# A change to a kernel

A Trainium2 kernel in Tile for eight cores. Each change is traced through the code before it is run; then its result is given, and at the end why.

## The inputs

From the reference program:

~~~python
kernel_name = 'mk_seq_postln_d2_jaxref_r4_42e2cf'
~~~

The reference program's inputs, by name, type and shape, before any split over the cores:

~~~text
L0_attn_x: bfloat16 [2, 1024, 512]
L0_attn_wq: bfloat16 [512, 512]
L0_attn_wk: bfloat16 [512, 128]
L0_attn_wv: bfloat16 [512, 128]
L0_attn_wo: bfloat16 [512, 512]
L0_ffn_w_fc: bfloat16 [2048, 512]
L0_ffn_w_proj: bfloat16 [512, 2048]
L1_attn_Wqk: bfloat16 [512, 512]
L1_attn_bqk: bfloat16 [512]
L1_attn_Wv: bfloat16 [512, 512]
L1_attn_bv: bfloat16 [512]
L1_attn_Wu: bfloat16 [512, 512]
L1_attn_bu: bfloat16 [512]
L1_attn_Wo: bfloat16 [512, 512]
L1_attn_bo: bfloat16 [512]
L1_attn_ln_g: bfloat16 [512]
L1_attn_ln_b: bfloat16 [512]
L1_ffn_gate_w: bfloat16 [16, 512]
L1_ffn_w_gate_up: bfloat16 [16, 512, 704]
L1_ffn_w_down: bfloat16 [16, 352, 512]
L1_ffn_shared_gate_up: bfloat16 [512, 1408]
L1_ffn_shared_down: bfloat16 [704, 512]
~~~

## The kernel

This version passes the check below. Parts that the changes do not touch are left out, as marked.

~~~python
import functools
from contextlib import ExitStack
import ml_dtypes
import numpy as np
import concourse.bass as bass
import concourse.tile as tile
from concourse import mybir
from concourse.libnrt import PhysicalAddress, get_dma_mask_from_physical, logical_to_physical_core_id
from concourse.kernels.custom_comms.mesh import tile_mesh_allgather_device
from concourse.kernels.custom_comms.operand import DstId, remote_transfer
BF = mybir.dt.bfloat16
F32 = mybir.dt.float32
ALU = mybir.AluOpType
ACT = mybir.ActivationFunctionType
AX = mybir.AxisListType
GROUPS = [list(range(8))]
CAP = 64
def input_shard_spec():
    return {}
def _tables():
    pos = (np.arange(8)[None, :] * 128 + np.arange(128)[:, None]).astype(np.float64)
    freq = (10000.0 ** (-(np.arange(8, dtype=np.float32) * np.float32(2.0 / 16)))).astype(np.float32)
    ph = pos[:, :, None].astype(np.float32) * freq[None, None, :]
    c, s = np.cos(ph.astype(np.float64)), np.sin(ph.astype(np.float64))
    cc = np.repeat(c, 2, axis=-1)
    ss = np.stack([-s, s], axis=-1).reshape(128, 8, 16)
    return np.stack([cc, ss], axis=1).astype(np.float32)
def _links(s, d, engine):
    out, se = [], s // 2
    lane = engine % 8
    if s // 4 != d // 4:
        lane = engine & 3 | (engine & 8) >> 1
        out.append((se, 3, lane))
        se ^= 3
    if se != d // 2:
        out.append((se, 1, lane))
    return out
# ... lines 38 to 45 left out
            def load(e):
                keys = [(s, e)] + _links(s, d, e)
                return sum(k in taken for k in keys), e
# ... lines 49 to 53 left out
def _cores(phys, node):
    logical = [logical_to_physical_core_id(g, node, trn_type="TRN2") for g in range(128)]
    first = logical.index(phys) // 8 * 8
    return tuple(logical[first:first + 8])
def push(tc, cc, i, pieces, only=None, waits=()):
    for arm in tc.SwitchCoreId([mybir.EngineType.Pool], n=512):
        rank, me = arm.logical % 8, arm.pa.phys
        cores = _cores(me, arm.node_id_4 & 1)
        masks = _engines(None if only is None else cores[only] % 8)
        for n, one in enumerate(pieces if isinstance(pieces, list) else [pieces]):
            sends = []
            for r, core in enumerate(cores):
                if only is None or r == only:
                    a, b = one(rank, r)
                    mask = masks[me % 8, core % 8]
                    assert mask & ~get_dma_mask_from_physical(me, core) == 0
                    pa = PhysicalAddress.from_phys(core)
                    sends.append(remote_transfer(dst_ids=[DstId(rid=pa.rid, pnc=pa.pnc)], dma_engine_mask=mask,
                                                 remote_sem=cc.sems[i + n].sem, src=a, dst=b))
            cc.remote_dma_fused(sends)
        if rank == only:
            for j in waits:
                cc.wait_inc(cc.sems[j], 16, acquire=[cc.shared_outs[j]])
def exchange(tc, dst, pieces):
    with tc.collective(replica_groups=GROUPS, shared_outs=[dst], sems=1) as cc:
        push(tc, cc, 0, pieces)
        cc.wait_inc(cc.sems[0], 8, acquire=[dst])
def _slow_path(tc, ins, out, cst_d, tab_d):
# ... lines 82 to 87 left out
    const = pp.tile([128, 640], BF, name="s_const")
    nc.sync.dma_start(out=const[:], in_=cst_d[:, 0:640])
    ident, ones, row0 = const[:, 0:128], const[:, 128:256], const[:, 512:640]
    X = pp.tile([128, 16, 512], F32, name="s_X")
    mh = pp.tile([128, 1], F32, name="s_mh")
    nc.gpsimd.memset(mh[:], -0.5)
    def mm():
        return ps.tile([128, 512], F32, name="s_mm")
    def trans(src, n=4, name="s_tT"):
        o = tp.tile([128, n, 128], BF, name=name)
        for c in range(0, n, 4):
            p = ps.tile([128, 4, 128], BF, name="s_tp")
            m = min(4, n - c)
            for k in range(m):
                nc.tensor.transpose(p[:, k, :], src[:, (c + k) * 128:(c + k + 1) * 128], ident)
            nc.vector.tensor_copy(out=o[:, c:c + m, :], in_=p[:, 0:m, :])
        return o
    def norm(dst, src, eps, n=1):
        st = tp.tile([128, 4, 6], F32, name="s_st")
        mv = tp.tile([128, 2], F32, name="s_mv")
        r = tp.tile([128, 1], F32, name="s_r")
        for i in range(n):
            nc.vector.bn_stats(out=st[:, i, :], in_=src[:, i * 512:(i + 1) * 512])
        nc.vector.bn_aggr(out=mv[:], in_=st[:, 0:n, :].rearrange("p a b -> p (a b)"))
        nc.vector.tensor_scalar(out=r[:], in0=mv[:, 1:2], scalar1=1.0, scalar2=eps, op0=ALU.mult, op1=ALU.add)
        nc.gpsimd.tensor_tensor(out=r[:], in0=r[:], in1=mh[:], op=ALU.pow)
        nc.vector.tensor_scalar(out=dst, in0=src, scalar1=mv[:, 0:1], scalar2=r[:], op0=ALU.subtract, op1=ALU.mult)
    def weight(pool, key, cols):
        w = pool.tile([128, 4, cols], BF, name="s_" + key)
        nc.sync.dma_start(out=w[:], in_=ins[key][:, :].rearrange("(k p) c -> p k c", p=128))
        return w
    def mul4(xT, W, c0=0, c1=512, bias=None):
        p = mm()
        if bias is not None:
            nc.tensor.matmul(p[:, 0:c1 - c0], lhsT=row0, rhs=bias, start=True, stop=False)
        for k in range(4):
            nc.tensor.matmul(p[:, 0:c1 - c0], lhsT=xT[:, k, :], rhs=W[:, k, c0:c1], start=(k == 0 and bias is None), stop=(k == 3))
        return p
    with ExitStack() as st:
# ... lines 127 to 129 left out
        xin = ap.tile([128, 16, 512], BF, name="s_xin")
        tabs = ap.tile([128, 2, 8, 16], F32, name="s_tabs")
# ... lines 132 to 136 left out
        q, kk, A = [ap.tile([128, 16, 512], BF, name="s_" + n) for n in ("q", "kk", "A")]
        v = ap.tile([128, 16, 128], BF, name="s_v")
        neg = ap.tile([128, 512], BF, name="s_neg")
        nc.gpsimd.memset(neg[:], 0.0)
        nc.gpsimd.affine_select(out=neg[:, 384:512], in_=neg[:, 384:512], compare_op=ALU.is_ge, fill=-1e30, base=0, pattern=[[-1, 128]], channel_multiplier=1)
        def rope(dst, src, t, heads):
            t1 = a2.tile([128, heads, 16], F32, name="s_r1")
            t2 = a2.tile([128, heads, 8, 2], F32, name="s_r2")
            s3 = src.rearrange("p (h d) -> p h d", d=16)
            s4 = src.rearrange("p (h i two) -> p h i two", two=2, i=8)
            nc.vector.tensor_tensor(out=t1[:], in0=s3, in1=tabs[:, 0, t % 8, :].unsqueeze(1).broadcast_to([128, heads, 16]), op=ALU.mult)
            for a in range(2):
                sn = tabs[:, 1, t % 8, :].rearrange("p (i two) -> p i two", two=2)[:, :, a]
                nc.vector.tensor_tensor(out=t2[:, :, :, a], in0=s4[:, :, :, 1 - a], in1=sn.unsqueeze(1).broadcast_to([128, heads, 8]), op=ALU.mult)
            nc.vector.tensor_tensor(out=dst, in0=t1[:], in1=t2[:].rearrange("p h i two -> p h (i two)"), op=ALU.add)
        for t in range(16):
            xT = trans(xin[:, t, :])
            rope(q[:, t, :].rearrange("p (h d) -> p h d", d=16), mul4(xT, wq)[:], t, 32)
            kr = a2.tile([128, 8, 1, 16], BF, name="s_kr")
# ... lines 156 to 158 left out
        vv = ap.tile([128, 16, 512], BF, name="s_vv")
# ... lines 160 to 162 left out
        with tc.For_i(0, 512, 16) as h:
            hT = []
            for i, src in enumerate((q, kk)):
                o = ap.tile([16, 16, 128], BF, name="s_hT%d" % i)
                for c in range(4):
                    p = ps.tile([128, 4, 128], BF, name="s_tp")
# ... lines 169 to 172 left out
            for t in range(16):
                b, i = t // 8, t % 8
                n = (i + 1) * 128
                S = pss.tile([128, 1024], F32, name="s_S")
# ... lines 177 to 182 left out
                mx = a2.tile([128, 2], F32, name="s_mx")
                nc.vector.tensor_reduce(out=mx[:, 0:1], in_=S[:, 0:n], axis=AX.X, op=ALU.max)
                nc.vector.tensor_scalar(out=mx[:, 0:1], in0=mx[:, 0:1], scalar1=-0.25, scalar2=None, op0=ALU.mult)
                P = a2.tile([128, 1024], BF, name="s_P")
                nc.scalar.activation(P[:, 0:n], S[:, 0:n], ACT.Exp, scale=0.25, bias=mx[:, 0:1], accum_out=mx[:, 1:2])
                PT = trans(P, i + 1, "s_PT%d" % (i // 4))
                acc = ps.tile([128, 16], F32, name="s_mm")
# ... lines 190 to 193 left out
        for t in range(16):
            p = mul4(trans(A[:, t, :]), wo)
            s = tp.tile([128, 512], F32, name="s_s")
            nc.vector.tensor_tensor(out=s[:], in0=p[:], in1=xin[:, t, :], op=ALU.add)
            norm(X[:, t, :], s[:], 1e-5)
    with ExitStack() as st:
        ap = st.enter_context(tc.sbuf_pool(name="s_ffn", bufs=1))
        w = [ap.tile([128, 16, 512], BF, name="s_w%d" % i) for i in range(2)]
        nc.sync.dma_start(out=w[0][:], in_=ins["L0_ffn_w_fc"][:, :].rearrange("(a p) d -> p a d", p=128))
        nc.sync.dma_start(out=w[1][:].rearrange("p (a f) d -> p a (f d)", f=4), in_=ins["L0_ffn_w_proj"][:, :].rearrange("(a p) d -> p a d", p=128))
        wab = ap.tile([128, 2], F32, name="s_wab")
        of = ap.tile([128, 128], F32, name="s_of")
# ... lines 206 to 210 left out
        gam = ap.tile([128, 2], F32, name="s_gam")
        thr = ap.tile([128, 2, 2], F32, name="s_thr")
# ... lines 213 to 215 left out
        wfT = ap.tile([128, 4, 2048], BF, name="s_wfT")
        wpT = ap.tile([128, 16, 512], BF, name="s_wpT")
        for i in range(2):
            for a in range(16):
                lo, hi = [tp.tile([128, 512], BF, name="s_" + n) for n in ("lo", "hi")]
                nc.vector.tensor_scalar(out=hi[:], in0=w[i][:, a, :], scalar1=thr[:, 0, i:i + 1], scalar2=None, op0=ALU.is_gt)
                nc.vector.tensor_scalar(out=lo[:], in0=w[i][:, a, :], scalar1=thr[:, 1, i:i + 1], scalar2=None, op0=ALU.is_lt)
                nc.vector.tensor_tensor(out=hi[:], in0=hi[:], in1=lo[:], op=ALU.subtract)
                p = ps.tile([128, 4, 128], BF, name="s_tp")
                for k in range(4):
# ... lines 226 to 230 left out
        with tc.For_i(0, 16, 1) as t:
            Xt = X[:, bass.ds(t, 1), :].rearrange("p a d -> p (a d)")
            xn = tp.tile([128, 512], BF, name="s_xn")
            norm(xn[:], Xt, 1e-6)
            xT = trans(xn)
            h = ap.tile([128, 2048], F32, name="s_h")
            for c in range(4):
                nc.scalar.activation(h[:, c * 512:(c + 1) * 512], mul4(xT, wfT, c * 512, (c + 1) * 512)[:], ACT.Gelu, scale=gam[:, 0:1])
            hn = ap.tile([128, 2048], BF, name="s_hn")
            norm(hn[:], h[:], 1e-6, 4)
# ... lines 241 to 244 left out
            s = tp.tile([128, 512], F32, name="s_s")
            nc.vector.scalar_tensor_tensor(out=s[:], in0=p[:], scalar=gam[:, 1:2], in1=Xt, op0=ALU.mult, op1=ALU.add)
            norm(Xt, s[:], 1e-5)
    with ExitStack() as st:
        ap = st.enter_context(tc.sbuf_pool(name="s_lin", bufs=1))
        wq, wv, wu, wo = [weight(ap, "L1_attn_" + k, 512) for k in ("Wqk", "Wv", "Wu", "Wo")]
        brow = ap.tile([128, 4, 512], BF, name="s_brow")
# ... lines 252 to 254 left out
        lng = ap.tile([128, 512], BF, name="s_lng")
        lnb = ap.tile([128, 512], BF, name="s_lnb")
        nc.sync.dma_start(out=lng[:], in_=ins["L1_attn_ln_g"][:].partition_broadcast(128))
        nc.sync.dma_start(out=lnb[:], in_=ins["L1_attn_ln_b"][:].partition_broadcast(128))
        q = ap.tile([128, 16, 512], BF, name="s_q2")
        u = ap.tile([128, 16, 512], BF, name="s_u2")
        kv = ap.tile([128, 2, 512], F32, name="s_kv")
        kvb = ap.tile([128, 2, 4, 128], BF, name="s_kvb")
        nc.vector.memset(kv[:], 0.0)
        nc.vector.memset(kvb[:], 0.0)
        def silu(dst, p):
            nc.scalar.activation(dst, p[:], ACT.Silu)
        for b in range(2):
            with tc.For_i(b * 8, b * 8 + 8, 1) as t:
                xh = tp.tile([128, 512], BF, name="s_xn")
                nc.vector.tensor_copy(out=xh[:], in_=X[:, bass.ds(t, 1), :].rearrange("p a d -> p (a d)"))
                xT = trans(xh)
                p = mul4(xT, wq, bias=brow[:, 0, :])
                e = tp.tile([128, 512], F32, name="s_s")
                nc.vector.tensor_scalar(out=e[:], in0=p[:], scalar1=0.0, scalar2=None, op0=ALU.min)
                nc.scalar.activation(e[:], e[:], ACT.Exp)
                qt = tp.tile([128, 512], BF, name="s_qt")
                nc.vector.scalar_tensor_tensor(out=qt[:], in0=e[:], scalar=-1.0, in1=p[:], op0=ALU.add, op1=ALU.max)
                nc.vector.tensor_copy(out=q[:, bass.ds(t, 1), :].rearrange("p a d -> p (a d)"), in_=qt[:])
                vt = tp.tile([128, 512], BF, name="s_vt")
                silu(vt[:], mul4(xT, wv, bias=brow[:, 1, :]))
                silu(u[:, bass.ds(t, 1), :].rearrange("p a d -> p (a d)"), mul4(xT, wu, bias=brow[:, 2, :]))
                p = mm()
                for j in range(4):
# ... lines 284 to 288 left out
            with tc.For_i(b * 8, b * 8 + 8, 1) as t:
                qt = tp.tile([128, 512], BF, name="s_qt")
# ... lines 291 to 295 left out
                o = tp.tile([128, 512], F32, name="s_o")
# ... lines 297 to 299 left out
                oh = tp.tile([128, 512], BF, name="s_xn")
                nc.vector.tensor_tensor(out=oh[:], in0=o[:], in1=u[:, bass.ds(t, 1), :].rearrange("p a d -> p (a d)"), op=ALU.mult)
                p = mul4(trans(oh), wo, bias=brow[:, 3, :])
                Xt = X[:, bass.ds(t, 1), :].rearrange("p a d -> p (a d)")
                s = tp.tile([128, 512], F32, name="s_s")
                nc.vector.tensor_tensor(out=s[:], in0=p[:], in1=Xt, op=ALU.add)
                norm(Xt, s[:], 1e-5)
    with ExitStack() as st:
        ap = st.enter_context(tc.sbuf_pool(name="s_moe", bufs=1))
        gw = ap.tile([16, 512], BF, name="s_gw")
        nc.sync.dma_start(out=gw[:], in_=ins["L1_ffn_gate_w"][:, :])
        gT = ap.tile([128, 4, 16], BF, name="s_gT")
        p = ps.tile([128, 4, 128], BF, name="s_tp")
# ... lines 313 to 316 left out
        sdn = ap.tile([128, 6, 512], BF, name="s_sdn")
        nc.sync.dma_start(out=sdn[:, 0:5, :], in_=ins["L1_ffn_shared_down"][0:640, :].rearrange("(k p) c -> p k c", p=128))
        nc.sync.dma_start(out=sdn[0:64, 5, :], in_=ins["L1_ffn_shared_down"][640:704, :])
        xTs = ap.tile([128, 16, 4, 128], BF, name="s_xTs")
        cw = ap.tile([128, 16, 16], F32, name="s_cw")
        def swiglu(h, xT, W, inter, n):
            for c0 in range(0, inter, n):
                g, up = mul4(xT, W, c0, c0 + n), mul4(xT, W, inter + c0, inter + c0 + n)
                s = tp.tile([128, 512], F32, name="s_s")
                nc.scalar.activation(s[:, 0:n], g[:, 0:n], ACT.Silu)
                nc.vector.tensor_tensor(out=h[:, c0:c0 + n], in0=s[:, 0:n], in1=up[:, 0:n], op=ALU.mult)
        for t in range(16):
            xh = tp.tile([128, 512], BF, name="s_xn")
            xl = tp.tile([128, 512], BF, name="s_xl")
            nc.vector.tensor_copy(out=xh[:], in_=X[:, t, :])
            nc.vector.tensor_tensor(out=xl[:], in0=X[:, t, :], in1=xh[:], op=ALU.subtract)
            xT, xlT = trans(xh), trans(xl, name="s_tL")
            nc.scalar.copy(out=xTs[:, t, :, :], in_=xT[:])
# ... lines 335 to 338 left out
            lg = tp.tile([128, 16], F32, name="s_lg")
            nc.vector.tensor_copy(out=lg[:], in_=p[:, 0:16])
            mx = tp.tile([128, 8], F32, name="s_mx8")
            nc.vector.max(out=mx[:], in_=lg[:])
            z = tp.tile([128, 2], F32, name="s_z")
            nc.vector.tensor_scalar(out=z[:, 0:1], in0=mx[:, 0:1], scalar1=-1.0, scalar2=None, op0=ALU.mult)
            ex = tp.tile([128, 16], F32, name="s_ex")
            nc.scalar.activation(ex[:], lg[:], ACT.Exp, bias=z[:, 0:1], accum_out=z[:, 1:2])
            nc.vector.reciprocal(out=z[:, 1:2], in_=z[:, 1:2])
            nc.vector.tensor_scalar(out=lg[:], in0=lg[:], scalar1=mx[:, 1:2], scalar2=None, op0=ALU.is_ge)
            nc.vector.scalar_tensor_tensor(out=cw[:, t, :], in0=ex[:], scalar=z[:, 1:2], in1=lg[:], op0=ALU.mult, op1=ALU.mult)
            h = tp.tile([128, 768], BF, name="s_hs")
# ... lines 351 to 358 left out
        with tc.For_i(0, 16, 1) as e:
            gu = ap.tile([128, 4, 704], BF, name="s_gu")
            dn = ap.tile([128, 3, 512], BF, name="s_dn")
# ... lines 362 to 364 left out
            for t in range(16):
                h = tp.tile([128, 384], BF, name="s_he")
# ... lines 367 to 374 left out
        for t in range(16):
            ob = tp.tile([128, 512], BF, name="s_ob")
# ... lines 377 to 379 left out
def kernel(tc, ins, outs):
# ... lines 381 to 403 left out
    def ev(i=None):
        cnt[0] += 1
        return (nc.vector.tensor_copy, nc.scalar.copy)[cnt[0] % 2 if i is None else i % 2]
    egu = [ep.tile([128, 4, 704], BF, name="egu%d" % i) for i in range(2)]
    edn = [ep.tile([128, 3, 512], BF, name="edn%d" % i) for i in range(2)]
    with ExitStack() as a_es:
# ... lines 410 to 416 left out
        const = cp.tile([128, 900], BF, name="const")
        nc.scalar.dma_start(out=const[:], in_=cst_d[:, :])
        xin = ap.tile([128, 16, 512], BF, name="xin", tag="xin")
        def load_x(c):
            nc.sync.dma_start(out=xin[:, c * 4:(c + 1) * 4, :],
                              in_=x[c // 2, c % 2 * 512:(c % 2 + 1) * 512, :].rearrange("(t p) d -> p t d", p=128))
        load_x(0)
        pid = nc.sync.partition_id()
        wqkv = ap.tile([128, 4, 96], BF, name="wqkv")
# ... lines 426 to 429 left out
        wf = ap.tile([128, 2, 1024], BF, name="wf")
# ... lines 431 to 445 left out
        tabs = ap.tile([128, 2, 8, 16], F32, name="tabs")
        nc.scalar.dma_start(out=tabs[:], in_=tab_d[:, :, :, :])
        xown = lp.tile([128, 2, 512], BF, name="xown")
        for b in range(2):
            nc.sync.dma_start(out=xown[:, b, :], in_=x[b, bass.ds(pid * 128, 128), :])
        def load_w(key):
            t = wp.tile([128, 4, 512], BF, name="w_" + key)
            nc.sync.dma_start(out=t[:], in_=ins[key][:, :].rearrange("(k p) c -> p k c", p=128))
            return t
# ... lines 455 to 459 left out
        brow = wp.tile([128, 4, 512], BF, name="brow")
        lng = wp.tile([128, 512], BF, name="lng")
        lnb = wp.tile([128, 512], BF, name="lnb")
        nc.sync.dma_start(out=lng[:], in_=ins["L1_attn_ln_g"][:].partition_broadcast(128))
        nc.sync.dma_start(out=lnb[:], in_=ins["L1_attn_ln_b"][:].partition_broadcast(128))
        gw = wp.tile([16, 512], BF, name="gw")
        nc.sync.dma_start(out=gw[:], in_=ins["L1_ffn_gate_w"][:, :])
        sgu = wp.tile([128, 4 * 1408 + 64], BF, name="sgu")
# ... lines 468 to 470 left out
        sdn = wp.tile([128, 6, 512], BF, name="sdn")
# ... lines 472 to 478 left out
        mhalf = cp.tile([128, 1], F32, name="mhalf")
        QT = ap.tile([128, 16, 4, 32], BF, name="QT")
        KT = ap.tile([128, 16, 4, 32], BF, name="KT")
        V = ap.tile([128, 16, 17], BF, name="V")
        KTm = ap.tile([128, 4, 2048], BF, name="KTm")
# ... lines 484 to 492 left out
        QTt = ap.tile([128, 2048], BF, name="QTt")
        wab = ap.tile([128, 2], F32, name="wab")
        def front(g):
            act = g < 2
            xT = sp.tile([128, 4, 512], BF, name="xT", bufs=2)
            for tp in range(2):
                t0 = g * 4 + tp * 2
                ps = ps_mm.tile([128, 4, 256], BF, name="mm")
# ... lines 501 to 505 left out
            pq = ps_mm.tile([128, 4, 96], F32, name="mm")
# ... lines 507 to 510 left out
            t1 = sp.tile([128, 4, 80], F32, name="rt1", bufs=2)
            t2 = sp.tile([128, 4, 80], F32, name="rt2", bufs=2)
# ... lines 513 to 524 left out
            kr = sp.tile([128, 4, 1, 16], BF, name="kr")
# ... lines 526 to 531 left out
            pk, pq2 = [ps_mm.tile([128, 512], BF, name="mm") for _ in range(2)]
# ... lines 533 to 540 left out
            for jp in range(2):
                sm = ps_mm.tile([128, 2, 4, 64], F32, name="mm")
# ... lines 543 to 550 left out
            pk = ps_mm.tile([128, 512], BF, name="mm")
# ... lines 552 to 555 left out
        fronts = [front(g) for g in range(4)]
        def pin(ins):
            return tc.keep_in_program_order(ins)
        def drain(gen):
            for _ in gen:
                pass
        zok = lp.tile([128, 4], F32, name="zok")
        def attention(works):
            asend = [lp.tile([128, 8, 64], BF, name="asend%d" % b) for b in range(2)]
            steps = [(b, c, kt, hp) for b in range(2) for c in range(2) for kt in range(4 * c + 4) for hp in range(2)]
            sts, accs, pTs = {}, {}, {}
            def scores(n):
                b, c, kt, hp = steps[n]
                drain(fronts[2 * b + c])
                lo = max(0, kt - 4 * c) * 128
                q0, kk = b * 1024 + c * 512, b * 1024 + kt * 128
                st = sts[n] = ps_st.tile([128, 2, 512], F32, name="st")
                for i in range(2):
                    nc.tensor.matmul(st[:, i, lo:512], lhsT=KTm[:, hp * 2 + i, kk:kk + 128], rhs=QTt[:, q0 + lo:q0 + 512], start=True, stop=True)
            def expo(n):
                b, c, kt, hp = steps[n]
                lo = max(0, kt - 4 * c) * 128
                st, pT = sts.pop(n), pt_pool.tile([128, 2, 512], BF, name="pT")
                pTs[n] = pT
                nc.scalar.activation(pT[:, :, lo:512], st[:, :, lo:512], ACT.Exp, scale=0.25)
                if kt >= 4 * c:
                    nc.gpsimd.affine_select(out=pT[:, :, lo:lo + 128], in_=pT[:, :, lo:lo + 128], compare_op=ALU.is_ge,
                                            fill=0.0, base=0, pattern=[[0, 2], [1, 128]], channel_multiplier=-1)
            def values(n):
                b, c, kt, hp = steps[n]
                first = (b, c) not in accs
                if first:
                    accs[b, c] = ps_acc.tile([128, 4, 4, 17], F32, name="acc")
# ... lines 589 to 596 left out
                rz = sp.tile([128, 4, 4, 1], F32, name="rz")
# ... lines 598 to 600 left out
                zj = sp.tile([128, 16], F32, name="zj")
# ... lines 602 to 618 left out
        wall = wlp.tile([128, 8, 2052], BF, name="wall")
        gam = cp.tile([128, 2], F32, name="gam")
        onesf = cp.tile([128, 128], F32, name="onesf")
        nc.gpsimd.memset(onesf[:], 1.0)
        wsall = ap.tile([1, 8, 2], F32, name="wsall")
        arecv = [lp.tile([128, 8, 64], BF, name="arecv%d" % b) for b in range(2)]
        def ternary():
            junk = ap.tile([128, 1024], BF, name="junk")
# ... lines 627 to 629 left out
            pw = ps_mm.tile([128, 2], F32, name="mm")
            nc.tensor.matmul(pw[:], lhsT=onesf[:], rhs=wab[:], start=True, stop=True)
            wsum = ap.tile([1, 2], F32, name="wsum")
# ... lines 633 to 636 left out
            pw2 = ps_mm.tile([128, 16], F32, name="mm")
            nc.tensor.matmul(pw2[:], lhsT=onesf[0:1, :], rhs=wsall[:].rearrange("p r f -> p (r f)"), start=True, stop=True)
            tc.keep_in_program_order(nc.vector.tensor_reduce(out=gam[:], in_=pw2[:].rearrange("p (r f) -> p f r", f=2), axis=AX.X, op=ALU.add))
            thr = ap.tile([128, 2, 2], F32, name="thr")
            nc.vector.tensor_scalar(out=gam[:], in0=gam[:], scalar1=1.0 / (2048 * 512), scalar2=None, op0=ALU.mult)
# ... lines 642 to 644 left out
            for i in range(2):
                thi = ap.tile([128, 1024], BF, name="thi")
                tlo = ap.tile([128, 1024], BF, name="tlo")
                nc.vector.tensor_scalar(out=thi[:], in0=wf[:, i, :], scalar1=thr[:, 0, i:i + 1], scalar2=None, op0=ALU.is_gt)
                nc.vector.tensor_scalar(out=tlo[:], in0=wf[:, i, :], scalar1=thr[:, 1, i:i + 1], scalar2=None, op0=ALU.is_lt)
                nc.vector.tensor_tensor(out=wf[:, i, :], in0=thi[:], in1=tlo[:], op=ALU.subtract)
                yield
            ps = ps_mm.tile([128, 4, 256], BF, name="mm")
# ... lines 653 to 657 left out
            ps = ps_mm.tile([128, 2, 512], BF, name="mm")
# ... lines 659 to 663 left out
            pc = ps_mm.tile([128, 4], F32, name="mm")
# ... lines 665 to 670 left out
        def spread_():
            cc.remote_dma_broadcast_einops(wall[:], wtT[:], remote_sem=cc.sems[1], repeat="R p f -> S p R f", local_sem=cc.sems[4])
            yield
        spread = spread_()
        def later():
            gens = (fronts[1], fronts[2], tern, fronts[3])
            for g in "1122322322322443434434":
                next(gens[int(g) - 1], None)
                yield
        wtT = ap.tile([128, 2052], BF, name="wtT")
# ... lines 681 to 689 left out
        P = {"mm": ps_mm}
        def rpow(o, var, mul, add):
            nc.vector.tensor_scalar(out=o, in0=var, scalar1=mul, scalar2=add, op0=ALU.mult, op1=ALU.add)
            nc.gpsimd.tensor_tensor(out=o, in0=o, in1=mhalf[:], op=ALU.pow)
        def mm():
            return P["mm"].tile([128, 512], F32, name="mm")
        def mmT():
            return P["mm"].tile([128, 4, 128], BF, name="mm")
        def mean_var(src, n=1):
            st6 = lp.tile([128, 2, 6], F32, name="st6", bufs=4)
            mv = lp.tile([128, 2], F32, name="mv", bufs=4)
            for i in range(n):
                nc.vector.bn_stats(out=st6[:, i, :], in_=src[:, i * (512 // n):(i + 1) * (512 // n)])
            nc.vector.bn_aggr(out=mv[:], in_=st6[:, 0:n, :].rearrange('p a b -> p (a b)'))
            return mv
        def transposed(src, o, i=0):
            ps = mmT()
            for k in range(4):
                nc.tensor.transpose(ps[:, k, :], src[:, k * 128:(k + 1) * 128], ident)
            ev(i)(out=o, in_=ps[:])
        def bias(bi, row):
            p = mm()
            nc.tensor.matmul(p[:], lhsT=row, rhs=brow[:, bi, :], start=True, stop=False)
            return p
        def proj(p, xT, W):
            for k in range(4):
                nc.tensor.matmul(p[:], lhsT=xT[:, k, :], rhs=W[:, k, :], start=False, stop=(k == 3))
        def affine(o, src, mv, r):
            nmr = f2.tile([128, 1], F32, name="nmr")
            nc.vector.scalar_tensor_tensor(out=nmr[:], in0=mv[:, 0:1], scalar=-1.0, in1=r[:], op0=ALU.mult, op1=ALU.mult)
            nc.scalar.activation(o, src, ACT.Identity, scale=r[:], bias=nmr[:])
        x3h, x3l, ug, ulb, masks, wr, sel, pout = [[None, None] for _ in range(8)]
        def chain(b):
            aT = lp.tile([128, 4, 128], BF, name="aT")
# ... lines 724 to 732 left out
            r1 = lp.tile([128, 2], F32, name="ar1", bufs=2)
# ... lines 734 to 736 left out
            xn = lp.tile([128, 512], BF, name="axn")
            nc.vector.tensor_scalar(out=xn[:], in0=s1[:], scalar1=mv[:, 0:1], scalar2=r1[:, 1:2], op0=ALU.subtract, op1=ALU.mult)
            xnT = lp.tile([128, 4, 128], BF, name="xnT", bufs=2)
            transposed(xn[:], xnT[:])
            x1 = lp.tile([128, 512], F32, name="x1_%d" % b)
            nc.vector.tensor_scalar(out=x1[:], in0=s1[:], scalar1=mv[:, 0:1], scalar2=r1[:, 0:1], op0=ALU.subtract, op1=ALU.mult)
            yield
            def fc(q):
                ph = P["mm"].tile([128, 4, 128], F32, name="mm")
                for j in range(4):
                    f = q * 4 + j
                    for k in range(4):
                        c0 = k * 256 + (f % 2) * 128
                        nc.tensor.matmul(ph[:, j, :], lhsT=wall[:, f // 2, c0:c0 + 128], rhs=xnT[:, k, :], start=(k == 0), stop=(k == 3))
                return ph[:]
            hh = fp.tile([128, 32, 128], BF, name="hh%d" % b, tag=("xg", "hh1")[b])
            hT, h2 = hh[:, 0:16, :], hh[:, 16:32, :]
            for q in range(4):
                nc.scalar.activation(hT[:, q * 4:q * 4 + 4, :], fc(q), ACT.Gelu, scale=gam[:, 0:1])
                nc.vector.tensor_tensor(out=h2[:, q * 4:q * 4 + 4, :], in0=hT[:, q * 4:q * 4 + 4, :], in1=hT[:, q * 4:q * 4 + 4, :], op=ALU.mult)
                yield
            py = mm()
            pst = ps_g.tile([128, 2], F32, name="gu")
# ... lines 760 to 767 left out
            sm = f2.tile([128, 4], F32, name="sm")
            nc.vector.tensor_scalar(out=sm[:, 2:3], in0=pst[:, 0:1], scalar1=-1.0 / 2048, scalar2=None, op0=ALU.mult)
            nc.vector.tensor_scalar(out=sm[:, 0:2], in0=pst[:], scalar1=1.0 / 2048, scalar2=None, op0=ALU.mult)
            vv = f2.tile([128, 1], F32, name="vv")
            nc.vector.scalar_tensor_tensor(out=vv[:], in0=sm[:, 2:3], scalar=sm[:, 0:1], in1=sm[:, 1:2], op0=ALU.mult, op1=ALU.add)
            rpow(vv[:], vv[:], 1.0, 1e-6)
            t = f2.tile([128, 512], F32, name="s1", tag="s1")
# ... lines 775 to 778 left out
            r = f2.tile([128, 1], F32, name="r2")
            rpow(r[:], mv[:, 1:2], 1.0, 1e-5)
            x2h = fp.tile([128, 512], BF, name="x2h%d" % b)
            nc.vector.tensor_scalar(out=x2h[:], in0=t[:], scalar1=mv[:, 0:1], scalar2=r[:], op0=ALU.subtract, op1=ALU.mult)
            x2 = f2.tile([128, 512], F32, name="x2f")
            affine(x2[:], t[:], mv, r)
            pq, pv = bias(0, row0), bias(1, row0)
            yield
            x2T = f2.tile([128, 4, 128], BF, name="x2T", tag="xnT")
            transposed(x2h[:], x2T[:])
            proj(pq, x2T, Wqk)
            t = f2.tile([128, 512], F32, name="el", tag="s1")
            nc.vector.tensor_scalar(out=t[:], in0=pq[:], scalar1=0.0, scalar2=None, op0=ALU.min)
            nc.scalar.activation(t[:], t[:], ACT.Exp)
            q = f2.tile([128, 512], BF, name="q", tag="q")
# ... lines 794 to 796 left out
            t = f2.tile([128, 512], F32, name="el", tag="s1")
            nc.scalar.activation(t[:], pv[:], ACT.Tanh, scale=0.5)
            v = f2.tile([128, 512], BF, name="v", tag="v")
            nc.vector.scalar_tensor_tensor(out=v[:], in0=t[:], scalar=1.0, in1=pv[:], op0=ALU.add, op1=ALU.mult)
            yield
            pkv = P["mm"].tile([128, 4, 32], F32, name="mm")
# ... lines 803 to 810 left out
            x2l = fp.tile([128, 512], BF, name="x2l%d" % b)
            pin(nc.vector.tensor_tensor(out=x2l[:], in0=x2[:], in1=x2h[:], op=ALU.subtract))
            pu = bias(2, row0)
            proj(pu, x2T, Wu)
            t = f2.tile([128, 512], F32, name="el", tag="s1")
            nc.scalar.activation(t[:], pu[:], ACT.Tanh, scale=0.5)
            u = f2.tile([128, 512], BF, name="u", tag="o")
            nc.vector.scalar_tensor_tensor(out=u[:], in0=t[:], scalar=1.0, in1=pu[:], op0=ALU.add, op1=ALU.mult)
            ug[b] = fp.tile([128, 512], BF, name="ug%d" % b)
            ulb[b] = fp.tile([128, 512], BF, name="ul%d" % b)
# ... lines 821 to 823 left out
            qT = f2.tile([128, 4, 128], BF, name="qT", tag="xnT")
            transposed(q[:], qT[:], 1)
            yield
            pin(cc2.wait_inc(cc2.sems[b], 8, acquire=[kva[b][:]]))
            pks = P["mm"].tile([128, 4, 32], F32, name="mm")
            for r in range(8):
# ... lines 830 to 834 left out
            po = P["mm"].tile([128, 4, 128], F32, name="mm")
# ... lines 836 to 839 left out
            r = f2.tile([128, 1], F32, name="r2")
            rpow(r[:], mv[:, 1:2], 1.0, 1e-5)
            o = f2.tile([128, 512], BF, name="o", tag="o")
            ow = f2.tile([128, 512], F32, name="ow", tag="s1")
            nc.vector.scalar_tensor_tensor(out=ow[:], in0=pof, scalar=mv[:, 0:1], in1=ug[b][:], op0=ALU.subtract, op1=ALU.mult)
            nc.vector.scalar_tensor_tensor(out=o[:], in0=ow[:], scalar=r[:], in1=ulb[b][:], op0=ALU.mult, op1=ALU.add)
            p = bias(3, row2)
            for x_ in (x2h, x2l):
                nc.tensor.matmul(p[:], lhsT=ident2, rhs=x_[:], start=False, stop=False)
            yield
            oT = f2.tile([128, 4, 128], BF, name="oT", tag="tT")
# ... lines 851 to 855 left out
            r = f2.tile([128, 1], F32, name="r2")
            rpow(r[:], mv[:, 1:2], 1.0, 4e-5)
            x3h[b] = fp.tile([128, 512], BF, name="x3h_%d" % b)
            x3 = f2.tile([128, 512], F32, name="x3f", tag="s1")
            if b == 0:
                affine(x3h[b][:], s[:], mv, r)
            else:
                nc.vector.tensor_scalar(out=x3h[b][:], in0=s[:], scalar1=mv[:, 0:1], scalar2=r[:], op0=ALU.subtract, op1=ALU.mult)
            affine(x3[:], s[:], mv, r)
            x3l[b] = fp.tile([128, 512], BF, name="x3l_%d" % b)
            nc.vector.tensor_tensor(out=x3l[b][:], in0=x3[:], in1=x3h[b][:], op=ALU.subtract)
            yield
            transposed(x3h[b], x3T[:, :, b * 128:(b + 1) * 128], 1)
            transposed(x3l[b], x3Tl[:, :, b * 128:(b + 1) * 128], 1)
            pl = P["mm"].tile([128, 16], F32, name="mm")
            for i, src in enumerate((x3T, x3Tl)):
                for k in range(4):
                    nc.tensor.matmul(pl[:], lhsT=src[:, k, b * 128:(b + 1) * 128], rhs=gwT[:, k, :], start=(i + k == 0), stop=(i == 1 and k == 3))
            lg = f2.tile([128, 16], F32, name="lg")
            nc.vector.tensor_copy(out=lg[:], in_=pl[:])
            mx = f2.tile([128, 8], F32, name="mx")
            nc.vector.max(out=mx[:], in_=lg[:])
            mk = fp.tile([128, 16], BF, name="mk%d" % b)
            nc.vector.tensor_scalar(out=mk[:], in0=lg[:], scalar1=mx[:, 1:2], scalar2=None, op0=ALU.is_ge)
            masks[b] = mk
            nm = f2.tile([128, 1], F32, name="nm")
            nc.vector.tensor_scalar(out=nm[:], in0=mx[:, 0:1], scalar1=-1.0, scalar2=None, op0=ALU.mult)
            ex = f2.tile([128, 16], F32, name="ex")
            z = f2.tile([128, 1], F32, name="z")
            nc.scalar.activation(ex[:], lg[:], ACT.Exp, bias=nm[:], accum_out=z[:])
            pp = P["mm"].tile([128, 16], F32, name="mm")
            nc.tensor.matmul(pp[:], lhsT=tri, rhs=mk[:], start=True, stop=(b == 0))
            if b == 1:
                nc.tensor.matmul(pp[:], lhsT=ones, rhs=masks[0][:], start=False, stop=True)
            posm = f2.tile([128, 16], BF, name="posm")
            nc.vector.tensor_tensor(out=posm[:], in0=pp[:], in1=mk[:], op=ALU.mult)
            yield
            sel[b] = fp.tile([128, CAP, 16], BF, name="sel%d" % b)
            pin(nc.vector.tensor_tensor(out=sel[b][:], in0=iotax[:], in1=posm[:].unsqueeze(1).broadcast_to([128, CAP, 16]), op=ALU.is_equal))
            yield
            nc.vector.tensor_reduce(out=bad[:, b:b + 1], in_=posm[:], axis=AX.X, op=ALU.max)
            nc.vector.reciprocal(out=z[:], in_=z[:])
            wr[b] = fp.tile([128, 16], BF, name="wr%d" % b)
            nc.vector.scalar_tensor_tensor(out=wr[b][:], in0=ex[:], scalar=z[:], in1=mk[:], op0=ALU.mult, op1=ALU.mult)
            yield
        def weights(b):
            sw = f2.tile([128, 16, CAP], BF, name="selw", tag="x2f")
            pin(nc.vector.tensor_tensor(out=sw[:].rearrange("p e c -> p c e"), in0=sel[b][:], in1=wr[b][:].unsqueeze(1).broadcast_to([128, CAP, 16]), op=ALU.mult))
            yield
            ps = P["mm"].tile([128, 8, 128], BF, name="mm")
            for r in range(8):
                nc.tensor.transpose(ps[:, r, :], sw[:, 2 * r:2 * r + 2, :].rearrange("p a c -> p (a c)"), ident)
            ev(b)(out=selT[:, :, b * 128:(b + 1) * 128], in_=ps[:])
            yield
        def shared(b):
            for c in range(0, 6, 2):
                pool, tag = ((ps_g, "gu"), (ps_o, "po1"), (ps_g, "gu"))[c // 2] if b == 0 else (P["mm"], "mm")
                p = pool.tile([128, 2, 2, 128], F32, name=tag)
                for i in range(2):
                    for a in range(2):
                        for k in range(4):
                            c0 = k * 1408 + a * 704 + (c + i) * 128
                            nc.tensor.matmul(p[:, a, i, :], lhsT=sgu[:, c0:c0 + 128], rhs=x3T[:, k, b * 128:(b + 1) * 128], start=(k == 0), stop=(k == 3))
                t = f2.tile([128, 2, 128], F32, name="ssil", tag="ssil")
                nc.scalar.activation(t[:], p[:, 0, :, :], ACT.Tanh, scale=0.5)
                nc.vector.scalar_tensor_tensor(out=t[:], in0=t[:], scalar=1.0, in1=p[:, 0, :, :], op0=ALU.add, op1=ALU.mult)
                nc.vector.scalar_tensor_tensor(out=hs[:, c:c + 2, b * 128:(b + 1) * 128], in0=t[:], scalar=0.5, in1=p[:, 1, :, :], op0=ALU.mult, op1=ALU.mult)
                yield
            yield
            pout[b] = ps_o.tile([128, 512], F32, name="po%d" % b)
            for c in range(6):
                kk = 128 if c < 5 else 64
                mo = nc.tensor.matmul(pout[b][:], lhsT=hs[0:kk, c, b * 128:(b + 1) * 128], rhs=sdn[0:kk, c, :], start=(c == 0), stop=False)
                if b == 1 and c == 0:
                    pin(mo)
            for i, x_ in enumerate((x3h[b], x3l[b])):
                nc.tensor.matmul(pout[b][:], lhsT=ident, rhs=x_[:], start=False, stop=(i == 1))
            yield
        iotax = lp.tile([128, CAP, 16], BF, name="iotax")
        nc.gpsimd.tensor_copy(out=iotax[:], in_=iota1.unsqueeze(2).broadcast_to([128, CAP, 16]))
        gwT = lp.tile([128, 4, 16], BF, name="gwT")
        cs = lp.tile([128, 512], F32, name="cs")
        chains = [chain(0), chain(1)]
        def mid():
            yield
            next(spread)
            yield
            pg = P["mm"].tile([128, 4, 16], BF, name="mm")
            for k in range(4):
                nc.tensor.transpose(pg[:, k, :], gw[:, k * 128:(k + 1) * 128], ident[0:16, 0:16])
            nc.vector.tensor_copy(out=gwT[:], in_=pg[:])
            for _ in range(6):
                yield
            pin(cc.wait_inc(cc.sems[2], 8, acquire=[arecv[0][:]]))
            for _ in range(4):
                yield
                next(chains[0])
            yield
        attention((later(), mid()))
        pin(cc.wait_inc(cc.sems[4], nc.gpsimd.remote_dma_broadcast_local_sem_inc, acquire_for_writing=[wtT[:]], block_collective=True))
        pin(cc.wait_inc(cc.sems[1], 16, acquire=[wall[:]]))
        cc.wait_inc(cc.sems[3], 8, acquire=[arecv[1][:]])
        cc_es.close()
    fp = es.enter_context(tc.sbuf_pool(name="ffn", bufs=1))
    f2 = es.enter_context(tc.sbuf_pool(name="ffn2", bufs=2))
    ps_mm = P["mm"] = es.enter_context(tc.psum_pool(name="ps_mm2", bufs=5))
    ps_o = es.enter_context(tc.psum_pool(name="ps_o", bufs=1))
    ps_g = es.enter_context(tc.psum_pool(name="ps_g", bufs=1))
    x3T = fp.tile([128, 4, 256], BF, name="x3T")
    x3Tl = fp.tile([128, 4, 256], BF, name="x3Tl")
    kvp = fp.tile([128, 2, 4, 32], BF, name="kvp")
    kva = [fp.tile([128, 8, 128], BF, name="kva%d" % b, tag="kva%d" % b) for b in range(2)]
    kvbd = fp.tile([128, 8, 128], BF, name="kvbd")
    hs = fp.tile([128, 6, 256], BF, name="hs")
    bad = fp.tile([128, 4], F32, name="bad")
    with tc.collective(replica_groups=GROUPS, shared_outs=[kva[0][:], kva[1][:]], sems=2) as cc2:
        for c in "01010101":
            next(chains[int(c)], None)
        cf = f2.tile([128, 4], F32, name="cf")
        nc.vector.tensor_reduce(out=cf[:], in_=wall[:, :, 2048:2052].rearrange("p r o -> p o r"), axis=AX.X, op=ALU.add)
        chl = f2.tile([128, 2, 4], BF, name="chl")
        nc.vector.tensor_copy(out=chl[:, 0, :], in_=cf[:])
        nc.vector.tensor_tensor(out=chl[:, 1, :], in0=cf[:], in1=chl[:, 0, :], op=ALU.subtract)
        cd = f2.tile([128, 2, 4, 128], BF, name="cd", tag="x2f")
        for i in range(2):
            nc.vector.tensor_tensor(out=cd[:, i], in0=ident.unsqueeze(1).broadcast_to([128, 4, 128]), in1=chl[:, i, :].unsqueeze(2).broadcast_to([128, 4, 128]), op=ALU.mult)
        next(chains[0])
        pcs = mm()
        for i in range(2):
            nc.tensor.matmul(pcs[:], lhsT=ones, rhs=cd[:, i].rearrange("p a b -> p (a b)"), start=(i == 0), stop=(i == 1))
        nc.vector.tensor_copy(out=cs[:], in_=pcs[:])
        next(chains[0])
        gens = {"0": chains[0], "1": chains[1], "e": shared(0)}
        for c in "1" + "0" + "11111" + "1" + "001011" + "00" + "11" + "00" + "11" + "01" + "01" + "0" + "e" + "0" + "1" + "e" + "1" + "e" + "01" + "ee":
            next(gens[c], None)
        for g in gens.values():
            drain(g)
    wl_es.close()
    ep2 = es.enter_context(tc.sbuf_pool(name="exp2", bufs=1, side="right"))
    selT = fp.tile([128, 8, 256], BF, name="selT")
    xg = ep2.tile([128, 2, 8, 4, CAP], BF, name="xg")
    rx = ep2.tile([128, 2, 8, 4, CAP], BF, name="rx")
    ys = ep2.tile([128, 2, 4, 512], BF, name="ys")
    ry = ep2.tile([128, 8, 2, 256], BF, name="ry")
    with tc.collective(replica_groups=GROUPS, shared_outs=[rx[:, 0], rx[:, 1]], sems=2) as cc:
        for i in range(2):
            for k in range(4):
                p = mm()
                for b in range(2):
                    nc.tensor.matmul(p[:], lhsT=x3h[b][:, k * 128:(k + 1) * 128], rhs=sel[b][:].rearrange("p c (r i) -> p i r c", i=2)[:, i],
                                     start=(b == 0), stop=(b == 1))
                ev(k)(out=xg[:, i, :, k, :], in_=p[:].rearrange("p (a c) -> p a c", c=CAP))
            push(tc, cc, i, lambda rank, r: (xg[:, i, r, :, :].rearrange("p k c -> p (k c)"), rx[:, i, rank, :, :].rearrange("p k c -> p (k c)")))
        for i in range(2):
            cc.wait_inc(cc.sems[i], 8, acquire=[rx[:, i]])
    shared1 = shared(1)
    wts = [weights(b) for b in range(2)]
    next(wts[0])
    for _ in range(3):
        next(shared1)
    next(wts[1])
    eh = fp.tile([128, 2, 3, 512], BF, name="eh", tag="xg")
    with tc.collective(replica_groups=GROUPS, shared_outs=[ry[0:64], ry[64:128, :, 0, :], ry[64:128, :, 1, :]], sems=3) as cc:
        for i in range(2):
            for c in range(3):
                m = 128 if c < 2 else 96
                p = [mm() for _ in range(2)]
                for a in range(2):
                    for k in range(4):
                        c0 = a * 352 + c * 128
                        nc.tensor.matmul(p[a][0:m, :], lhsT=egu[i][:, k, c0:c0 + m], rhs=rx[:, i, :, k, :], start=(k == 0), stop=(k == 3))
                s = f2.tile([128, 512], F32, name="esil", tag="s1")
                nc.scalar.activation(s[0:m, :], p[0][0:m, :], ACT.Silu)
                nc.vector.tensor_tensor(out=eh[0:m, i, c, :], in0=s[0:m, :], in1=p[1][0:m, :], op=ALU.mult)
            if i == 0:
                drain(wts[0])
                drain(wts[1])
            for hf in range(1 + i):
                n = 512 // (1 + i)
                for g in range(4):
                    py = mm()
                    for c in range(3):
                        m = 128 if c < 2 else 96
                        nc.tensor.matmul(py[:, 0:n], lhsT=eh[0:m, i, c, g * 128:(g + 1) * 128], rhs=edn[i][0:m, c, hf * n:hf * n + n], start=(c == 0), stop=(c == 2))
                    ev(g)(out=ys[:, i, g, hf * n:hf * n + n], in_=py[:, 0:n])
                push(tc, cc, i + hf, lambda rank, r: (ys[r % 2 * 64:r % 2 * 64 + 64, i, r // 2, hf * n:hf * n + n],
                                                      ry[64:128, rank, hf, :] if i else ry[0:64, rank, :, :].rearrange("p h c -> p (h c)")))
        drain(shared1)
        pin(cc.wait_inc(cc.sems[0], 8, acquire=[ry[0:64]]))
        for hf in range(2):
            pin(cc.wait_inc(cc.sems[1 + hf], 8, acquire=[ry[64:128, :, hf, :]]))
            for b in range(2):
                for r in range(8):
                    nc.tensor.matmul(pout[b][:, hf * 256:hf * 256 + 256], lhsT=selT[:, r, b * 128:(b + 1) * 128], rhs=ry[:, r, hf, :],
                                     start=False, stop=(r == 7), skip_group_check=True)
    nc.vector.tensor_scalar(out=bad[:, 0:2], in0=bad[:, 0:2], scalar1=CAP + 0.5, scalar2=None, op0=ALU.is_gt)
    nc.vector.tensor_reduce(out=bad[:, 2:3], in_=zok[:], axis=AX.X, op=ALU.add)
    nc.vector.tensor_scalar(out=bad[:, 2:3], in0=bad[:, 2:3], scalar1=63.5, scalar2=None, op0=ALU.is_lt)
    nc.vector.tensor_reduce(out=bad[:, 3:4], in_=bad[:, 0:3], axis=AX.X, op=ALU.max)
    oa = [fp.tile([128, 8, 520], BF, name="oa%d" % b, tag=("hh1", "xg")[b]) for b in range(2)]
    nc.vector.memset(oa[0][:, :, 512:520], 0.0)
    with tc.collective(replica_groups=GROUPS, shared_outs=[oa[0][:], oa[1][:]], sems=2) as cc:
        mvs, rs = [], []
        for b in range(2):
            mvs.append(mean_var(pout[b], 2))
            rs.append(f2.tile([128, 1], F32, name="r2"))
            rpow(rs[b][:], mvs[b][:, 1:2], 1.0, 1e-5)
        obs = [f2.tile([128, 520], BF, name="ob") for _ in range(2)]
        for b in range(2):
            nc.vector.tensor_copy(out=obs[b][:, 512:520], in_=bad[:, 3:4].broadcast_to([128, 8]))
        obi = nc.vector.tensor_scalar(out=obs[0][:, 0:512], in0=pout[0][:], scalar1=mvs[0][:, 0:1], scalar2=rs[0][:], op0=ALU.subtract, op1=ALU.mult)
        affine(obs[1][:, 0:512], pout[1][:], mvs[1], rs[1])
        push(tc, cc, 0, [lambda rank, r, b=b: (obs[b][:], oa[b][:, rank, :]) for b in range(2)], only=0, waits=(0, 1))
    with tc.If(pid == 0):
        for b in range(2):
            nc.sync.dma_start(out=out[b, :, :].rearrange("(r p) d -> p r d", p=128), in_=oa[b][:, :, 0:512])
    tc.keep_in_program_order(obi)
    tc.keep_in_program_order(nc.vector.tensor_reduce(out=bad[:, 0:1], in_=oa[0][:, :, 512], axis=AX.X, op=ALU.max))
    pf = ps_mm.tile([128, 512], F32, name="mm")
    nc.tensor.matmul(pf[0:1, 0:1], lhsT=bad[:, 0:1], rhs=onesf[:, 0:1], start=True, stop=True)
    flag = cp.tile([1, 1], mybir.dt.int32, name="flag")
    nc.vector.tensor_copy(out=flag[:], in_=pf[0:1, 0:1])
    redo = nc.values_load(flag[0:1, 0:1], min_val=0, max_val=1024)
    es.close()
    with tc.If(redo > 0):
        _slow_path(tc, ins, out, cst_d, tab_d)
~~~

## The check

Each version is built for the chip and then run in the instruction-level simulator with its race detector on. The run must end, and the outputs must be finite and agree with the reference within bounds. A version can fail by a data race, a semaphore race, a deadlock, NaN or inf, wrong values, a read of memory that it has not written, or a refusal by the build. The simulator fills memory that was never written with NaN and refuses most reads of bytes that still belong to an earlier tile. Tile gives a tile its slot at its first write; tiles of one tag take their slots in the order in which the code first writes them, while other ready work may be reordered; a deadlock over slots is found when the kernel is built.

## Change 1, to the kernel above

~~~diff
--- before.py
+++ after.py
@@ -1063,13 +1063,14 @@
         obs = [f2.tile([128, 520], BF, name="ob") for _ in range(2)]
         for b in range(2):
             nc.vector.tensor_copy(out=obs[b][:, 512:520], in_=bad[:, 3:4].broadcast_to([128, 8]))
-        obi = nc.vector.tensor_scalar(out=obs[0][:, 0:512], in0=pout[0][:], scalar1=mvs[0][:, 0:1], scalar2=rs[0][:], op0=ALU.subtract, op1=ALU.mult)
-        affine(obs[1][:, 0:512], pout[1][:], mvs[1], rs[1])
+        nc.vector.tensor_scalar(out=obs[0][:, 0:512], in0=pout[0][:], scalar1=mvs[0][:, 0:1], scalar2=rs[0][:], op0=ALU.subtract, op1=ALU.mult)
+        nmr = f2.tile([128, 1], F32, name="nmr")
+        pin(nc.vector.scalar_tensor_tensor(out=nmr[:], in0=mvs[1][:, 0:1], scalar=-1.0, in1=rs[1][:], op0=ALU.mult, op1=ALU.mult))
+        nc.scalar.activation(obs[1][:, 0:512], pout[1][:], ACT.Identity, scale=rs[1][:], bias=nmr[:])
         push(tc, cc, 0, [lambda rank, r, b=b: (obs[b][:], oa[b][:, rank, :]) for b in range(2)], only=0, waits=(0, 1))
     with tc.If(pid == 0):
         for b in range(2):
             nc.sync.dma_start(out=out[b, :, :].rearrange("(r p) d -> p r d", p=128), in_=oa[b][:, :, 0:512])
-    tc.keep_in_program_order(obi)
     tc.keep_in_program_order(nc.vector.tensor_reduce(out=bad[:, 0:1], in_=oa[0][:, :, 512], axis=AX.X, op=ALU.max))
     pf = ps_mm.tile([128, 512], F32, name="mm")
     nc.tensor.matmul(pf[0:1, 0:1], lhsT=bad[:, 0:1], rhs=onesf[:, 0:1], start=True, stop=True)
~~~

### Trace

1. The diff, in order.
- The `obi =` binding is dropped; the `tensor_scalar` that writes `obs[0][:, 0:512]` from `pout[0]` stays with the same operands.
- `affine(obs[1][:, 0:512], pout[1][:], mvs[1], rs[1])` is written out inline: an `nmr` tile `[128, 1]` F32 from `f2` (bufs=2), one `scalar_tensor_tensor` on VectorE, now inside `pin(...)`, and one ScalarE `activation`.
- `tc.keep_in_program_order(obi)` after the `If` is removed.
No semaphore, bank or shape changes.

2. Is the inlined code the same arithmetic? `affine` has `nmr = f2.tile([128, 1], F32, name="nmr")`, then `in0=mv[:, 0:1], scalar=-1.0, in1=r[:], op0=ALU.mult, op1=ALU.mult`, then `nc.scalar.activation(o, src, ACT.Identity, scale=r[:], bias=nmr[:])`. With o = `obs[1][:, 0:512]`, src = `pout[1][:]`, mv = `mvs[1]`, r = `rs[1]`, the new lines match term by term. The value is r*x - mean*r, as before.

3. Does the tag for `nmr` change? In `affine` the tile has name "nmr" in `f2`; the inline one has the same name and pool. The tag defaults to the name, so the same two slots serve it. Earlier holders are the `affine` calls in `chain`, for x2, x3h[0] and x3; each one's last reader is its ScalarE activation. All those activations feed x3l or x2l, which were consumed long before `pout` was complete. The slot is free without any later instruction, and growth is zero bytes.

4. What does `pin` cover? `def pin(ins): return tc.keep_in_program_order(ins)` is defined in `kernel` inside the first `with ExitStack() as a_es` block; a Python `with` makes no scope, and `pin(cc.wait_inc(cc.sems[0], 8, acquire=[ry[0:64]]))` already uses it after that block. The name resolves. It receives an instruction, as in `pin(nc.vector.tensor_tensor(out=x2l[:], ...))`.

5. Can the pinned VectorE instruction close a cycle? Pinned instructions keep their traced order, as this step assumes. Those before it include the waits on `cc.sems[0]` and `cc.sems[1 + hf]` of the ry collective; the one after is the `tensor_reduce` into `bad[:, 0:1]`. The nmr product needs `mvs[1]`, from `bn_stats` on `pout[1]`, and `rs[1]` from `rpow`. `pout[1]` is finished by matmuls behind the last ry wait, traced earlier. So it depends only on earlier work, and nothing earlier in the pinned order depends on it. No cycle.

6. What did the removed pin do? In the old code `obi` was passed to `keep_in_program_order` after the `If`, just before the pinned reduce. That bore on the order of the `obs[0]` write alone. Does any hazard rest on it? The reduce reads `oa[0][:, :, 512]` and writes `bad[:, 0:1]`. The obs[0] write touches `pout[0]`, `mvs[0]`, `rs[0]` and `obs[0][:, 0:512]`: no bytes in common. The copy of `bad[:, 3:4]` into `obs[b][:, 512:520]` is a separate instruction and was not pinned in either version; `bad[:, 3:4]` also differs from the column the reduce writes.

7. Could the reduce now be placed on the VectorE queue ahead of the obs[0] write, where it would wait for data that rank 0 itself must send? On core 0, `oa[0]` is filled by `push(..., only=0, waits=(0, 1))`, whose send for n = 0 reads `obs[0][:]`, and whose `wait_inc(cc.sems[j], 16, acquire=[cc.shared_outs[j]])` comes after the sends. The reduce reads `oa[0]`, a shared output of that collective, so it depends on the `SwitchCoreId` block. That block reads `obs[0]` and `obs[1]`, hence depends on both writes. The chain obs[0] write -> push -> reduce is a data chain, and a scheduler that orders by dependencies cannot place the reduce first. On cores other than 0 the same traced dependencies hold, as the arms share one program.

8. Could the unpinned obs[0] write instead drift, or the pinned nmr hurt it? If nmr is ahead, the queue holds nmr then obs[0]. Neither reads the other's output. Both precede the push by data. Banks: `pout[0]` and `pout[1]` are tags "po0" and "po1" of `ps_o`, two live tiles, so two banks. VectorE reading `pout[0]` while ScalarE reads `pout[1]` touches different banks, which the Trainium skill's PSUM page permits. `bn_stats` on `pout[1]` against the activation is ordered through `mvs[1]`.

9. Same-engine read after write: `rs[1]` is written on GpSimd by `pow`, `mvs[1]` by `bn_aggr`, both then read by the nmr product. The VectorE page says the DRAIN does not make such reads safe, so a semaphore is needed; these are tracked tiles and Tile inserts it, pinned or not. The activation's `bias=nmr[:]` crosses engines under the same tracking.

10. Operands: `scalar_tensor_tensor` takes two `[128, 1]` F32 SBUF inputs starting at partition 0, the same quadrant. The ScalarE read of PSUM and BF write to SBUF are legal.

11. Weighing: only scheduling freedom changes. The riskiest place is the order of the obs[0] write against the pinned reduce, closed by `push(tc, cc, 0, [lambda rank, r, b=b: (obs[b][:], oa[b][:, rank, :]) ...` which reads `obs[0]` before `oa[0]` is acquired. The forecast is a pass, with a small residue for builder behaviour around the pinned order.

Verdict before the run: it passes the check (chance of passing: 91 in 100).

### Result

The version passed the check.

## Why change 1 passed

A near version deadlocked:

~~~text
concourse.bass_interp.DeadlockException: Deadlock detected!
Core 0, ins I-6969, InstTensorScalarPtr from kernel.py::1066 deadlocked waiting for instruction I-6971, InstTensorScalarPtr from kernel.py::1068 to start in instruction I-6969
Core 0, ins I-6971, InstTensorScalarPtr from kernel.py::1068 deadlocked waiting for instruction I-6969, InstTensorScalarPtr from kernel.py::1066 to start in instruction I-6971
Core 0, ins I-6972, InstActivation from kernel.py::1069 deadlocked waiting for instruction I-6971, InstTensorScalarPtr from kernel.py::1068 to complete in instruction I-6972
[cut]
~~~

From that version to this one:

~~~diff
--- before.py
+++ after.py
@@ -1064,5 +1064,5 @@
         for b in range(2):
             nc.vector.tensor_copy(out=obs[b][:, 512:520], in_=bad[:, 3:4].broadcast_to([128, 8]))
-        obi = nc.vector.tensor_scalar(out=obs[0][:, 0:512], in0=pout[0][:], scalar1=mvs[0][:, 0:1], scalar2=rs[0][:], op0=ALU.subtract, op1=ALU.mult)
+        nc.vector.tensor_scalar(out=obs[0][:, 0:512], in0=pout[0][:], scalar1=mvs[0][:, 0:1], scalar2=rs[0][:], op0=ALU.subtract, op1=ALU.mult)
         nmr = f2.tile([128, 1], F32, name="nmr")
         pin(nc.vector.scalar_tensor_tensor(out=nmr[:], in0=mvs[1][:, 0:1], scalar=-1.0, in1=rs[1][:], op0=ALU.mult, op1=ALU.mult))
@@ -1072,5 +1072,4 @@
         for b in range(2):
             nc.sync.dma_start(out=out[b, :, :].rearrange("(r p) d -> p r d", p=128), in_=oa[b][:, :, 0:512])
-    tc.keep_in_program_order(obi)
     tc.keep_in_program_order(nc.vector.tensor_reduce(out=bad[:, 0:1], in_=oa[0][:, :, 512], axis=AX.X, op=ALU.max))
     pf = ps_mm.tile([128, 512], F32, name="mm")
~~~

The deciding point is the order of the pin calls against the order of the code. Here `pin(nc.vector.scalar_tensor_tensor(out=nmr[:], ...` is called where the instruction is made, and the next pin is the `tensor_reduce` into `bad[:, 0:1]`, which stands later. Pin order and code order agree. The `obs[0][:, 0:512]` write is unpinned, and it is held before the reduce by data: the push reads `obs[0]`, and the reduce reads the acquired `oa[0]`.

The near version kept `obi` and called `tc.keep_in_program_order(obi)` after the `If`, so an earlier instruction was pinned after `nmr`. Its message names that pair. I-6969 (the `obs[0]` write) waits for I-6971 (the `nmr` product) to start, and I-6971 waits for I-6969 to start. The activation I-6972 only waits for I-6971. Likely both edges come from the pin calls; the message does not label them.

The starting kernel also pinned `obi` late. Its `nmr` product inside `affine` was unpinned, so no pinned instruction is printed between the creation of `obi` and its pin call. The rule comes from the message and the code.

On a chip. No chip run of this version is shown, and a pass in the simulator leaves that open.

The trace in hindsight. The forecast was right. Step 7 was right: data, not the removed pin, orders the `obs[0]` write before the reduce. Step 5 found no cycle, but it assumed "Pinned instructions keep their traced order" and never asked what a pin called long after its instruction does. That assumption holds here for the `nmr` product and the reduce; the near run shows that a late call breaks it. Step 6 saw the late pin removed but tested only for a lost hazard, not for a cycle it prevented. Step 8's "the queue holds nmr then obs[0]" is likely the wrong order: the code writes `obs[0]` first, and in the near version's message the `nmr` product waits for that write to start. Step 3 rests partly on left-out lines of `chain`. The result settles the doubt about builder behaviour.

To carry over. When an instruction is newly pinned, look for an instruction of the same engine that is created before it but pinned by a later call; compare the order of the `keep_in_program_order` calls with the order of creation.
